# A change to a kernel

A Trainium2 kernel in Tile for eight cores. Each change is traced through the code before it is run; then its result is given, and at the end why.

## The inputs

From the reference program:

~~~python
kernel_name = 'mk_adj_resnorm_d2_adj_r2_4d058d'
~~~

The reference program's inputs, by name, type and shape, before any split over the cores:

~~~text
x: bfloat16 [3327, 256]
adj: bfloat16 [3327, 3327]
L0_gnn_Wks: bfloat16 [8, 256, 64]
L0_gnn_Wqs: bfloat16 [8, 256, 64]
L0_gnn_Wvs: bfloat16 [8, 256, 64]
L0_gnn_Wo: bfloat16 [8, 64, 256]
L1_gnn_W_sa: bfloat16 [256, 256]
L1_gnn_a_sa: bfloat16 [1, 512]
L1_gnn_W_gcnb: bfloat16 [256, 256]
L1_gnn_b_gcnb: bfloat16 [256]
L1_gnn_Wa: bfloat16 [1, 512]
L1_gnn_ba: bfloat16 [1]
L1_gnn_Wb: bfloat16 [1, 512]
L1_gnn_bb: bfloat16 [1]
~~~

## The kernel

This version passes the check below. Parts that the changes do not touch are left out, as marked.

~~~python
import concourse.bass as bass
from concourse import mybir
F32 = mybir.dt.float32
BF = mybir.dt.bfloat16
ACTF = mybir.ActivationFunctionType
ALU = mybir.AluOpType
RG = [list(range(8))]
N = 3327
D = 256
Q = 416
NT = 26
EYE = 1.0078125
EB = 22
LO, HI = 1e-20, 1e30
FE = mybir.ALL_ENGINES
QB = [(0, 128), (128, 128), (256, 128), (384, 32)]
def input_shard_spec():
    return {}
def kernel(tc, ins, outs):
    nc = tc.nc
    x, adj, out = ins["x"], ins["adj"], outs[0]
    Wq, Wk, Wv, Wo = (ins["L0_gnn_W" + s] for s in ("qs", "ks", "vs", "o"))
# ... lines 23 to 25 left out
    with pool as sb, psp as ps, epool as ep:
# ... lines 27 to 30 left out
        xq = sb.tile([128, 3, D], BF, name="xq")
        xq3 = sb.tile([32, D], BF, name="xq3")
        wq = sb.tile([128, 2, 8, 64], BF, name="wq")
        wk = sb.tile([128, 2, 8, 64], BF, name="wk")
        wv = sb.tile([128, 2, 8, 64], BF, name="wv")
        wo = sb.tile([128, 4, D + 8], BF, name="wo")
        xl = sb.tile([128, 2, D], BF, name="xl")
        arow = [(sb, ep)[k // 2].tile([104, 3328], BF, tag=("z", "u")[k // 2], bufs=2, name=f"arow{k}") for k in range(4)]
        arow3 = sb.tile([32, 3328], BF, tag="t3", name="arowl")
        blk = sb.tile([128, 3, 128], BF, name="blk")
        last = (pid * 2911 + 6) // 7 + 415
        def load_w(eng, w, src, h0, h1):
            for c in range(2):
                eng.dma_start(out=w[:, c, h0:h1], in_=src[h0:h1, c * 128:(c + 1) * 128, :].rearrange("h p k -> p h k"))
# ... lines 45 to 52 left out
        def load_adj(k):
            n = 103 if k == 3 else 104
            nc.sync.dma_start(out=arow[k][0:n, 0:N], in_=adj[bass.ds(pid * Q + 104 * k, n), :])
        load_adj(0)
        load_adj(1)
        ident = sb.tile([128, 128], BF, name="ident")
        eyec = sb.tile([128, 128], BF, name="eyec")
        ones = sb.tile([128, 128], BF, name="ones")
        identf = sb.tile([128, 128], F32, name="identf")
        epst = sb.tile([128, 1], F32, name="epst")
        s_all = sb.tile([128, 3, 4, 2], F32, name="s_all")
# ... lines 64 to 73 left out
        mhalf = sb.tile([128, 1], F32, name="mhalf")
        nc.vector.memset(mhalf[:], -0.5)
        warm = sb.tile([128, 1], BF, name="warm")
# ... lines 77 to 79 left out
        sel = sb.tile([128, 2], F32, name="sel")
        sel4 = sb.tile([128, 1], F32, name="sel4")
# ... lines 82 to 84 left out
        def spsum(dt=F32, n=512, name="s"):
            return ps.tile([128, 2, n], dt, tag="s", bufs=3, name=name)
        flip = [0]
        def bank(dt=F32, name="bk"):
            flip[0] ^= 1
            return ps.tile([128, 512 if dt == F32 else 1024], dt, tag=("o", "sm")[flip[0]], bufs=1, name=name)
        def cp(eng, dst, src):
            (eng.copy if eng is nc.scalar else eng.tensor_copy)(dst, src)
# ... lines 93 to 95 left out
        xqT = sb.tile([128, 2, Q], BF, name="xqT")
        xlT = sb.tile([128, 2, D], BF, name="xlT")
# ... lines 98 to 103 left out
        qTs = sb.tile([128, 4, Q], BF, name="qT")
        qT = [qTs[:, p] for p in range(4)]
        kvs = [sb.tile([128, 768], BF, name=f"kvs{p}") for p in range(4)]
        kvs0 = kvs[0]
        kv = sb.tile([128, 4, 8, 768], BF, name="kv")
        kvg = [kv[:, p] for p in range(4)]
        kl = sb.tile([128, 4, D], BF, name="kl")
        vl = sb.tile([128, 4, D], BF, name="vl")
        def proj(dst, w, p, src, n, eng):
            t = bank()
            for c in range(2):
                nc.tensor.matmul(t[:, 0:n], lhsT=w[:, c, 2 * p:2 * p + 2, :].rearrange("p h k -> p (h k)"), rhs=src[:, c, 0:n], start=(c == 0), stop=(c == 1))
            cp(eng, dst, t[:, 0:n])
# ... lines 117 to 125 left out
        def bc(i, dst, src, pat="R p f -> S p R f"):
            incs.append((i, cc.remote_dma_broadcast_einops(dst, src, remote_sem=cc.sems[i], repeat=pat), dst))
# ... lines 128 to 140 left out
        wsa = sb.tile([128, 2, D], BF, name="wsa")
        wgb = sb.tile([128, 2, 258], BF, name="wgb")
        asab = sb.tile([128, 2, D], BF, name="asab")
        w8 = sb.tile([128, 2, 8], BF, name="w8")
        w4, w4l = w8[:, :, 0:4], w8[:, :, 4:8]
        brow = sb.tile([1, 258], BF, name="brow")
# ... lines 147 to 153 left out
        nc.sync.dma_start(out=asab[:].rearrange("p a b -> p (a b)"), in_=ins["L1_gnn_a_sa"][0:1, :].to_broadcast([128, 512]))
        nc.sync.dma_start(out=brow[:, 0:256], in_=ins["L1_gnn_b_gcnb"][:].rearrange("(a b) -> a b", a=1))
        nc.sync.dma_start(out=brow[:, 256:257], in_=ins["L1_gnn_ba"][:].rearrange("(a b) -> a b", a=1))
        nc.sync.dma_start(out=brow[:, 257:258], in_=ins["L1_gnn_bb"][:].rearrange("(a b) -> a b", a=1))
        blk3 = sb.tile([32, 128], BF, name="blk3")
        svT = sb.tile([128, 4, 128], BF, name="svT")
        aT = sb.tile([128, NT, Q], BF, name="aT")
        al = sb.tile([104, 4, 2, 128], BF, name="al")
        def eye(k, eng):
            own = arow[k][:, bass.ds(pidv * Q + 104 * k, 104)]
            nc.vector.tensor_tensor(out=own, in0=own, in1=eyec[0:104, 0:104], op=ALU.max)
            eng.tensor_copy(al[:, k].rearrange("p j (r c) -> p (j r) c", c=32), arow[k][:].rearrange("p (r c) -> p r c", c=Q)[:, :, 384:416])
        def transpose_adj(k, engs, gs=(0, 1, 2)):
            for g in gs:
                pt = bank(BF, "pa")
                ts = list(range(9 * g, min(9 * g + 9, NT)))
                for i, t in enumerate(ts):
                    c0 = (t // 3) * Q + (t % 3) * 128
                    src = arow[k][:, c0:c0 + 128] if t < 24 else al[:, k, t - 24, :]
                    nc.tensor.transpose(pt[:, 104 * i:104 * i + 104], src, ident[0:104, 0:104])
                cp(engs[g], aT[:, ts[0]:ts[-1] + 1, 104 * k:104 * k + 104], pt[:, 0:104 * len(ts)].rearrange("p (a b) -> p a b", b=104))
        ats = sb.tile([128, 4, Q], BF, name="at")
        at = [ats[:, p] for p in range(4)]
        def kT(p, t):
            if t < 24:
                return kvg[p][:, t // 3, (t % 3) * 128:(t % 3) * 128 + 128]
            return kl[:, p, (t - 24) * 128:(t - 24) * 128 + 128]
        def vt(p, t):
            if t < 24:
                return kvg[p][:, t // 3, 384 + (t % 3) * 128:512 + (t % 3) * 128]
            return vl[:, p, (t - 24) * 128:(t - 24) * 128 + 128]
        acc = {}
        es = {}
        def qk(p, t):
            s = spsum(name="sc")
            for h in range(2):
                r = slice(64 * h, 64 * h + 64)
                nc.tensor.matmul(s[:, h, 0:Q], lhsT=kT(p, t)[r, :], rhs=qT[p][r, :], start=True, stop=True)
            e = es[p, t] = ep.tile([128, 2, Q], BF, tag="e", bufs=EB, name="e")
            nc.scalar.activation(e[:], s[:, :, 0:Q], ACTF.Exp, scale=0.125)
        def mask(p, t):
            e = es[p, t]
            nc.vector.tensor_tensor(out=e[:], in0=e[:], in1=aT[:, t:t + 1, :].to_broadcast([128, 2, Q]), op=ALU.mult)
        def av(p, t):
            if t == 0:
                acc[p] = (ps.tile([128, 512], F32, tag="o", bufs=1, name="o"), ps.tile([128, 512], F32, tag="sm", bufs=1, name="sm"))
            v = vt(p, t)
            for h in range(2):
                r = slice(64 * h, 64 * h + 64)
                nc.tensor.matmul(acc[p][0][r, 0:Q], lhsT=v[:, r], rhs=es[p, t][:, h, :], start=(t == 0), stop=(t == NT - 1))
            if t == NT - 1:
                oS = nrm[p] = [ep.tile([128, Q], F32, tag="oS", bufs=1, name="oS")]
                nc.vector.tensor_copy(oS[0][:], acc[p][0][:, 0:Q])
        def sums(p, t):
            for h in range(2):
                g = 32 * h + 64 * (t % 2)
                nc.tensor.matmul(acc[p][1][g:g + 32, 0:Q], lhsT=ones[:, 0:32], rhs=es[p, t][:, h, :], start=(t < 2), stop=(t >= NT - 2), tile_position=(0, g))
            if t == NT - 1:
                smS = ep.tile([128, Q], F32, tag="smS", bufs=1, name="smS")
                nrm[p].append(smS)
                if p < 3:
                    nc.vector.tensor_copy(smS[:], acc[p][1][:, 0:Q])
                else:
                    nc.scalar.copy(smS[:, 0:256], acc[p][1][:, 0:256])
                    nc.vector.tensor_copy(smS[:, 256:Q], acc[p][1][:, 256:Q])
        nrm = {}
        def norm_b(p):
            smS = nrm[p][1]
            st = spsum(name="st")[:, 0, 0:8]
            for b, (q0, n) in enumerate(QB):
                nc.tensor.matmul(st[0:n, 2 * b:2 * b + 2], lhsT=smS[:, q0:q0 + n], rhs=sel[:], start=True, stop=True)
            def post():
                sa = s_all[:, p].rearrange("p a b -> p (a b)")
                nc.vector.tensor_copy(sa[:, 0:6], st[:, 0:6])
                nc.vector.tensor_copy(sa[0:32, 6:8], st[0:32, 6:8])
                rr = ep.tile([128, 8], F32, tag="rr", bufs=2, name="rr")
                nc.vector.reciprocal(rr[:], sa)
                rp = ep.tile([128, 8, 64], F32, tag="rp", bufs=1, name="rp")
                nrm[p].append(rp)
                nc.vector.tensor_copy(rp[:], rr[:].unsqueeze(2).to_broadcast([128, 8, 64]))
            return post if p == 2 else post()
        def norm_c(p):
            oS, smS, rp = nrm[p]
            st = spsum(name="st")
            for b, (q0, n) in enumerate(QB):
                nc.tensor.transpose(st[:, 0, q0:q0 + n], rp[0:n, 2 * b:2 * b + 2, :].rearrange("p a b -> p (a b)"), identf[0:n, 0:n])
            def post():
                nc.vector.tensor_tensor(out=at[p], in0=oS[:], in1=st[:, 0, 0:Q], op=ALU.mult)
            return post if p == 2 else post()
        eye(0, nc.gpsimd)
        transpose_adj(0, (nc.scalar, nc.vector, nc.scalar))
        proj(qT[0], wq, 0, xqT, Q, nc.vector)
        eye(1, nc.gpsimd)
        transpose_adj(1, (nc.vector, nc.scalar, nc.vector))
        for i, inc, dst in incs:
            cc.wait_inc(cc.sems[i], inc, acquire=[dst])
        def xl_t():
            pt = bank(BF)
            for c in range(2):
                for j in range(2):
                    nc.tensor.transpose(pt[:, 256 * c + 128 * j:256 * c + 128 * j + 128], xl[:, j, 128 * c:128 * c + 128], ident[:])
            nc.vector.tensor_copy(xlT[:].rearrange("p a b -> p (a b)"), pt[:, 0:512])
        def mm(out, lhsT, rhs):
            for c in range(2):
                nc.tensor.matmul(out, lhsT=lhsT(c), rhs=rhs(c), start=(c == 0), stop=(c == 1))
        def w2(w, p):
            return lambda c: w[:, c, 2 * p:2 * p + 2, :].rearrange("p h k -> p (h k)")
        def kv_proj(p):
            t = spsum()
            mm(t[:, 0, 0:384], w2(wk, p), lambda c: xqT[:, c, 0:384])
            for b in range(3):
                mm(t[:, 1, 128 * b:128 * b + 128], lambda c: xqT[:, c, 128 * b:128 * b + 128], w2(wv, p))
            nc.vector.tensor_copy(kvs[p][:].rearrange("p (a b) -> p a b", b=384), t[:, :, 0:384])
        def ql_proj(p):
            t = spsum()
            if p:
                mm(t[:, 0, 0:Q], w2(wq, p), lambda c: xqT[:, c, :])
            mm(t[:, 1, 0:256], w2(wk, p), lambda c: xlT[:, c, :])
            for j in range(2):
                mm(t[:, 1, 256 + 128 * j:384 + 128 * j], lambda c: xlT[:, c, 128 * j:128 * j + 128], w2(wv, p))
            if p:
                nc.vector.tensor_copy(qT[p], t[:, 0, 0:Q])
            nc.vector.tensor_copy(kl[:, p, :], t[:, 1, 0:256])
            nc.vector.tensor_copy(vl[:, p, :], t[:, 1, 256:512])
        def eye_t(k, g):
            if g == 0:
                eye(k, nc.gpsimd)
            transpose_adj(k, (nc.vector,) * 3, (g,))
        def send(p):
            bc(p + 1, kvg[p], kvs[p][:])
            i, inc, dst = incs[-1]
            cc.wait_inc(cc.sems[i], inc, acquire=[dst])
        tiles = [(p, t) for p in range(4) for t in range(NT)]
        fill = {0: [xl_t], 2: [lambda: ql_proj(0)],
                7: [lambda: eye_t(2, 0)], 8: [lambda: eye_t(2, 1)], 9: [lambda: eye_t(2, 2)],
# ... lines 289 to 293 left out
        srg = sb.tile([128, 8, 3], F32, name="srg")
        srd = nc.dram_tensor("srd", [256, 1], F32)
        x1d = nc.dram_tensor("x1d", [256, D], BF)
        ex = {}
        def open_x1():
            ex["x1g"] = [ep.tile([128, 8, D], BF, tag="u", bufs=2, name=f"x1g{b}") for b in range(2)] + [sb.tile([128, 8, D], BF, tag="t3", name="x1g2")]
            ex["cm"] = tc.collective(replica_groups=RG, shared_outs=[srg[:], *(g[:] for g in ex["x1g"]), srd[:, :], x1d[:, :]], sems=6)
            ex["cc"] = ex["cm"].__enter__()
        def bcx(i, dst, src, pat="R p f -> S p R f"):
            c = ex["cc"]
            inc = c.remote_dma_broadcast_einops(dst, src, remote_sem=c.sems[i], repeat=pat)
            c.wait_inc(c.sems[i], inc, acquire=[dst])
        masked = [0]
        def masks(hi):
            for i in range(masked[0], min(hi, len(tiles))):
                mask(*tiles[i])
            masked[0] = hi
        wlr = sb.tile([128, 2, 2], F32, name="wlr")
        junk = sb.tile([128, D], F32, name="junk")
        wlf = sb.tile([128, 2, 2], F32, name="wlf")
        wsum = sb.tile([128, 4], F32, name="wsum")
        wof = sb.tile([128, 4, 4], F32, name="wof")
        def small():
            a3 = arow3[:].rearrange("p (r c) -> p r c", c=Q)
            nc.vector.tensor_copy(blk3[:].rearrange("p (r c) -> p r c", c=32), a3[:, bass.ds(pidv // 4 * 4, 4), 384:416])
            g = nc.gpsimd
            for c in range(2):
                for i in range(2):
                    g.tensor_tensor(out=junk[:], in0=wsa[:, c, :], in1=asab[:, i, :], op=ALU.mult)
                    n = D
                    while n > 1:
                        n //= 2
                        o = junk[:, 0:n] if n > 1 else wlr[:, c, i:i + 1]
                        g.tensor_tensor(out=o, in0=junk[:, 0:n], in1=junk[:, n:2 * n], op=ALU.add)
            g.tensor_copy(w4[:, :, 0:2], wlr[:])
            g.memset(w4l, 0.0)
            g.tensor_tensor(out=wlf[:], in0=wlr[:], in1=w4[:, :, 0:2], op=ALU.subtract)
            g.tensor_copy(w4l[:, :, 0:2], wlf[:])
        def small_w():
            pt = spsum(BF, 1024, "pw")
            for c in range(2):
                for p in range(4):
                    nc.tensor.transpose(pt[:, 0, 512 * c + 128 * p:512 * c + 128 * p + 128], wo[:, p, 128 * c:128 * c + 128], ident[:])
            woT = ep.tile([128, 8, 128], BF, tag="rp", bufs=1, name="woT")
            nc.vector.tensor_copy(woT[:].rearrange("p a b -> p (a b)"), pt[:, 0, :])
            return woT
        def small_x(woT):
            t = spsum(name="wx")
            for p in range(5):
                k = 0
                for c in range(2):
                    for w in (w4, w4l):
                        nc.tensor.matmul(t[:, 0, 4 * p:4 * p + 4], lhsT=(woT[:, 4 * c + p, :] if p < 4 else ones[:]), rhs=w[:, c, :], start=(k == 0), stop=(k == 3))
                        k += 1
            nc.vector.tensor_copy(wof[:].rearrange("p a b -> p (a b)"), t[:, 0, 0:16])
# ... lines 349 to 352 left out
        def small_t():
            pt = spsum(BF, 1024, "pa")
            for b in range(3):
                nc.tensor.transpose(pt[:, 0, 128 * b:128 * b + 128], blk[:, b, :], ident[:])
            nc.tensor.transpose(pt[:, 0, 384:416], blk3[:], ident[0:32, 0:32])
            nc.vector.tensor_copy(svT[:].rearrange("p a b -> p (a b)")[:, 0:Q], pt[:, 0, 0:Q])
        counts = [0, 0, 6, 6, 6, 8, 6, 6, 6, 4, 4, 6, 6, 6, 8, 6, 6]
        nxt = 0
        for j, n in enumerate(counts):
            group = tiles[nxt:nxt + n]
            nxt += n
            def scores(lo, hi):
                for i in range(lo, min(hi, len(tiles))):
                    qk(*tiles[i])
                    for f in fill.get(i, ()):
                        f()
# ... lines 369 to 382 left out
        def yp(b):
            return (ya, yb)[b // 2][0:QB[b][1], b % 2, 0:D]
        def y_mm(y, b, first, ps_):
            q0, n = QB[b]
            y = y[0:n, b % 2, 0:D + 8]
            for p in ps_:
                nc.tensor.matmul(y, lhsT=at[p][:, q0:q0 + n], rhs=wo[:, p, :], start=(p == 0), stop=(p == 3))
                if p == 0:
                    nc.tensor.matmul(y[:, 0:D], lhsT=ident[0:n, 0:n], rhs=(xq[:, b, :] if b < 3 else xq3[:]), start=False, stop=False)
                    for c in range(2):
                        nc.tensor.matmul(y[:, D:D + 8], lhsT=xqT[:, c, q0:q0 + n], rhs=w8[:, c, :], start=False, stop=False)
        ok = sb.tile([128, 33], F32, name="ok")
        okb = sb.tile([128, 1], BF, name="okb")
        bad = sb.tile([1, 1], mybir.dt.int32, name="bad")
        sv = s_all[:].rearrange("p a b c -> p (a b c)")
        nc.vector.tensor_scalar(out=ok[:, 0:24], in0=sv, scalar1=LO, scalar2=None, op0=ALU.is_ge)
        nc.vector.scalar_tensor_tensor(out=ok[:, 0:24], in0=sv, scalar=HI, in1=ok[:, 0:24], op0=ALU.is_le, op1=ALU.mult)
        nc.vector.tensor_reduce(out=ok[:, 32:33], in_=ok[:, 0:24], op=ALU.min, axis=mybir.AxisListType.X)
        qk(3, 24)
        qk(3, 25)
        masks(len(tiles))
        for g in (range(90, 98), range(98, 101), range(101, 104)):
            for i in g:
                av(*tiles[i])
            for i in g:
                sums(*tiles[i])
        mv = [sb.tile([128, 4, 2], F32, name=f"mv{i}") for i in range(2)]
        for m in mv:
            nc.vector.memset(m[:], 1.0)
        rs = [sb.tile([128, 4], F32, name=f"rs{i}") for i in range(2)]
        nm = [sb.tile([128, 4], F32, name="nm")]
        x1f = sb.tile([128, 4, D], F32, tag="z", bufs=2, name="x1f")
        x1b = sb.tile([128, 4, D], BF, name="x1b")
        x1l = sb.tile([128, 2, D], BF, name="x1l")
        srl = sb.tile([128, 2], F32, name="srl")
        sx = sb.tile([128, 4, 4], F32, name="sx")
        lr = ep.tile([128, 4, 128], F32, tag="rp2", bufs=1, name="lr")
        x1g = ex["x1g"]
        def ln_stats(k, b, z, n):
            st = ep.tile([128, 6], F32, tag="st", bufs=4, name="st")
            nc.vector.bn_stats(st[0:n, :], z)
            nc.vector.bn_aggr(mv[k][0:n, b, :], st[0:n, :])
        def rstd1(b, n):
            r = rs[1][0:n, b:b + 1]
            nc.vector.tensor_scalar_add(r, mv[1][0:n, b, 1:2], 1e-5)
            nc.gpsimd.tensor_tensor(out=r, in0=r, in1=mhalf[0:n, :], op=ALU.pow)
        def ln_apply(k, d, z, b, n, eng):
            if eng is nc.scalar:
                nc.scalar.activation(d, z, ACTF.Identity, scale=rs[k][0:n, b:b + 1], bias=nm[k][0:n, b:b + 1])
            else:
                eng.tensor_scalar(out=d, in0=z, scalar1=mv[k][0:n, b, 0:1], scalar2=rs[k][0:n, b:b + 1], op0=ALU.subtract, op1=ALU.mult)
        nc.scalar.activation(warm[:], epst[:], ACTF.Sqrt)
        oS, smS = nrm[3]
        st = ps.tile([128, 512], F32, tag="sm", bufs=1, name="st")
        QF = (0, 128, 256, 288)
        fp = spsum(name="fp")
        ya = spsum(name="ya")
        yb = spsum(name="yb")
        y_mm(ya, 0, True, range(3))
        for b, q0 in enumerate(QF):
            nc.tensor.matmul(st[:, Q + 2 * b:Q + 2 * b + 2], lhsT=smS[:, q0:q0 + 128], rhs=sel[:], start=True, stop=True)
        y_mm(ya, 1, True, range(3))
        y_mm(yb, 3, True, range(3))
        rr = ep.tile([128, 8], F32, tag="rr", bufs=2, name="rr")
        nc.vector.reciprocal(rr[:], st[:, Q:Q + 8])
        rp = ep.tile([128, 8, 64], F32, tag="rp", bufs=1, name="rp")
        nc.vector.tensor_copy(rp[:], rr[:].unsqueeze(2).to_broadcast([128, 8, 64]))
        nc.vector.tensor_scalar(out=ok[:, 24:32], in0=st[:, Q:Q + 8], scalar1=LO, scalar2=None, op0=ALU.is_ge)
        nc.vector.scalar_tensor_tensor(out=ok[:, 24:32], in0=st[:, Q:Q + 8], scalar=HI, in1=ok[:, 24:32], op0=ALU.is_le, op1=ALU.mult)
        nc.vector.tensor_reduce(out=okb[:], in_=ok[:, 24:33], op=ALU.min, axis=mybir.AxisListType.X)
        for b, q0 in enumerate(QF):
            nc.tensor.transpose(st[:, q0:q0 + 128], rp[:, 2 * b:2 * b + 2, :].rearrange("p a b -> p (a b)"), identf[:])
        y_mm(yb, 2, True, range(3))
        nc.tensor.matmul(fp[0:1, 0, 0:1], lhsT=okb[:], rhs=ones[:, 0:1], start=True, stop=True)
        def at3(b):
            q0, n = QB[b]
            nc.vector.tensor_tensor(out=at[3][:, q0:q0 + n], in0=oS[:, q0:q0 + n], in1=st[:, q0:q0 + n], op=ALU.mult)
        def stats0(b):
            n = QB[b][1]
            ln_stats(0, b, yp(b), n)
        def rstd0():
            r = rs[0][:]
            nc.scalar.activation(r, mv[0][:, :, 1], ACTF.Sqrt, bias=epst[:])
            t = ep.tile([128, 4, 4], F32, tag="st2", bufs=1, name="t")
            mu = mv[0][:, :, 0].unsqueeze(1).to_broadcast([128, 4, 4])
            nc.vector.tensor_tensor(out=t[:], in0=wsum[:].unsqueeze(2).to_broadcast([128, 4, 4]), in1=mu, op=ALU.mult)
            for k, op in ((0, ALU.subtract), (4, ALU.add)):
                lo = D + k
                nc.vector.tensor_tensor(out=t[:, :, 0:2], in0=ya[:, :, lo:lo + 4].rearrange("p b i -> p i b"), in1=t[:, :, 0:2], op=op)
                nc.vector.tensor_tensor(out=t[:, :, 2], in0=yb[:, 0, lo:lo + 4], in1=t[:, :, 2], op=op)
                nc.vector.tensor_tensor(out=t[0:32, :, 3], in0=yb[0:32, 1, lo:lo + 4], in1=t[0:32, :, 3], op=op)
            nc.vector.reciprocal(r, r)
            nc.vector.tensor_tensor(out=sx[:], in0=t[:], in1=r.unsqueeze(1).to_broadcast([128, 4, 4]), op=ALU.mult)
            nc.vector.scalar_tensor_tensor(out=nm[0][:], in0=mv[0][:, :, 0], scalar=-1.0, in1=r, op0=ALU.mult, op1=ALU.mult)
        def fallback():
            top = sb.tile([128, 2, Q], F32, tag="t2", name="top")[:]
            fb = sb.tile([128, 2, 2, Q], F32, tag="z", bufs=2, name="fb")
            sm, mb = fb[:, 0], fb[:, 1]
            bias = ep.tile([128, 1, Q], F32, tag="e", bufs=EB, name="bias")
            e = ep.tile([128, 2, Q], BF, tag="e", bufs=EB, name="fe")
            mx = ep.tile([128, 4], F32, tag="rr", bufs=2, name="mx")
            mxr = ep.tile([128, 4, 128], F32, tag="rp", bufs=1, name="mxr")
            tp, o, den = yb, acc[3][0], st
            qc = ep.tile([128, 1, Q], BF, tag="e", bufs=EB, name="qc")
            kc = ep.tile([128, 2, 128], BF, tag="e", bufs=EB, name="kc")
            def masked_scores(p, t):
                if isinstance(t, tuple):
                    r, b = t
                    src = kv[:, bass.ds(p, 1), bass.ds(r, 1), :].rearrange("p a r (c n) -> p (a r c) n", c=2)
                    nc.scalar.copy(kc[:], src[:, :, 128 * b:128 * b + 128])
                    a = aT[:, bass.ds(r * 3 + b, 1), :]
                else:
                    for i, w in enumerate((kl, vl)):
                        nc.scalar.copy(kc[:, i:i + 1, :], w[:, bass.ds(p, 1), 128 * (t - 24):128 * (t - 24) + 128])
                    a = aT[:, t:t + 1, :]
                for h in range(2):
                    r = slice(64 * h, 64 * h + 64)
                    nc.tensor.matmul(ya[:, h, 0:Q], lhsT=kc[r, 0, :], rhs=qc[r, 0, :], start=True, stop=True)
                nc.vector.tensor_scalar(out=bias[:], in0=a, scalar1=-1.0, scalar2=10.24, op0=ALU.add, op1=ALU.mult)
                nc.vector.scalar_tensor_tensor(out=bias[:], in0=bias[:], scalar=1e30, in1=bias[:], op0=ALU.mult, op1=ALU.min)
                nc.vector.tensor_tensor(out=sm, in0=ya[:, :, 0:Q], in1=bias[:].to_broadcast([128, 2, Q]), op=ALU.add)
            def largest(p, t):
                masked_scores(p, t)
                nc.vector.tensor_tensor(out=top, in0=top, in1=sm, op=ALU.max)
            def attend(p, t, first=False, last_=False):
                masked_scores(p, t)
                nc.vector.tensor_tensor(out=sm, in0=sm, in1=mb, op=ALU.subtract)
                nc.scalar.activation(e[:], sm, ACTF.Exp, scale=0.125)
                for h in range(2):
                    r = slice(64 * h, 64 * h + 64)
                    nc.tensor.matmul(o[r, 0:Q], lhsT=kc[:, 1, r], rhs=e[:, h, :], start=first, stop=last_)
                for h in range(2):
                    r = slice(64 * h, 64 * h + 64)
                    nc.tensor.matmul(den[r, 0:Q], lhsT=ones[:, 0:64], rhs=e[:, h, :], start=first, stop=last_)
            with tc.For_i(0, 4) as p:
                nc.vector.memset(top, -3e38)
# ... lines 519 to 524 left out
                for h in range(2):
                    for b, q0 in enumerate(QF):
                        nc.tensor.transpose(tp[:, 0, 128 * b:128 * b + 128], top[:, h, q0:q0 + 128], identf[:])
                    nc.vector.tensor_reduce(out=mx[:], in_=tp[:, 0, :].rearrange("p (a b) -> p a b", b=128), op=ALU.max, axis=mybir.AxisListType.X)
                    nc.vector.tensor_copy(mxr[:], mx[:].unsqueeze(2).to_broadcast([128, 4, 128]))
                    for b, q0 in enumerate(QF):
                        nc.tensor.transpose(tp[:, 1, q0:q0 + 128], mxr[:, b, :], identf[:])
                    nc.vector.tensor_copy(mb[:, h, :], tp[:, 1, 0:Q])
                attend(p, 24, first=True)
                with tc.For_i(0, 8) as r:
                    for b in range(3):
                        attend(p, (r, b))
                attend(p, 25, last_=True)
                nc.vector.reciprocal(top[:, 0, :], den[:, 0:Q])
                nc.vector.tensor_tensor(out=ats[:, bass.ds(p, 1), :], in0=o[:, 0:Q].unsqueeze(1), in1=top[:, 0:1, :], op=ALU.mult)
            for b in range(4):
                y_mm((ya, yb)[b // 2], b, True, range(4))
        for b in range(4):
            at3(b)
        y_mm(ya, 0, False, (3,))
        y_mm(ya, 1, False, (3,))
        y_mm(yb, 2, False, (3,))
        y_mm(yb, 3, False, (3,))
        nc.vector.tensor_scalar(out=bad[:], in0=fp[0:1, 0, 0:1], scalar1=127.5, scalar2=None, op0=ALU.is_lt)
        for b in range(4):
            stats0(b)
        rstd0()
        def keep_warm(k):
            for i in range(k):
                nc.tensor.matmul(fp[:, 1, 0:Q], lhsT=ones[:], rhs=xqT[:, 0, :], start=True, stop=True)
        keep_warm(6)
        flag = nc.values_load(bad[0:1, 0:1], engines=FE, skip_runtime_bounds_check_because="a comparison gives 0 or 1")
        with tc.If(flag != 0, preferred_fallthrough_block=False):
            fallback()
            for b in range(4):
                stats0(b)
            rstd0()
        def apply0(b, eng):
            n = QB[b][1]
            ln_apply(0, x1b[0:n, b, :], yp(b), b, n, eng)
        slp = ps.tile([128, 512], F32, tag="sm", bufs=1, name="slp")
        keep_warm(2)
        apply0(0, nc.scalar)
        nc.vector.tensor_copy(lr[:], sx[:, 0, :].unsqueeze(2).to_broadcast([128, 4, 128]))
        apply0(1, nc.vector)
        bcx(0, srg[:], sx[:, 1, 0:3])
        bcx(2, x1g[0][:], x1b[:, 0, :])
        bcx(1, srd[:, :], sx[0:32, 1, 3:4], "R p f -> S (R p) f")
        bcx(3, x1g[1][:], x1b[:, 1, :])
        apply0(2, nc.scalar)
        apply0(3, nc.vector)
        nc.scalar.activation(warm[:], epst[:], ACTF.Exp)
        bcx(4, x1g[2][:], x1b[:, 2, :])
        bcx(5, x1d[:, :], x1b[0:32, 3, :], "R p f -> S (R p) f")
        ex["cm"].__exit__(None, None, None)
        nc.sync.dma_start(out=srl[:], in_=srd[:, :].rearrange("(j p) f -> p (j f)", p=128))
        nc.sync.dma_start(out=x1l[:], in_=x1d[:, :].rearrange("(j p) f -> p j f", p=128))
        for b, (q0, n) in enumerate(QB):
            nc.tensor.transpose(slp[:, q0:q0 + n], lr[0:n, b, :], identf[0:n, 0:n])
        keep_warm(4)
# ... lines 585 to 587 left out
        def x1t(t):
            return x1g[t % 3][:, t // 3, :] if t < 24 else x1l[:, t - 24, :]
        order = [3 * r + b for b in range(3) for r in range(8)] + [24, 25]
        cl = sb.tile([128, 1, Q], BF, name="cl")
        nc.scalar.activation(cl[:, 0, :], slp[:, 0:Q], ACTF.Exp, scale=-0.01)
        def x1_res(b):
            n = QB[b][1]
            ln_apply(0, x1f[0:n, b, :], yp(b), b, n, nc.scalar)
        es = {}
        ets = []
        for g in range(NT // 2):
            a, b = order[2 * g:2 * g + 2]
            et = ep.tile([128, 2, Q], BF, tag="e", bufs=EB, name="et")
            es[a], es[b] = et[:, 0, :], et[:, 1, :]
            ets.append(et)
        POOL_E = (3, 5, 6, 8, 9, 11, 12)
        e1s = [ep.tile([128, 2, Q], BF, tag="e", bufs=EB, name="e1") for k in range(5)]
        def pre(g, eng):
            a, b = order[2 * g:2 * g + 2]
            eng.tensor_tensor(out=ets[g][:], in0=aT[:, a:b + 1:b - a, :], in1=cl[:].to_broadcast([128, 2, Q]), op=ALU.mult)
        for g in POOL_E:
            pre(g, nc.gpsimd)
        for g in range(3):
            pre(g, nc.vector)
        nsr = sb.tile([128, 26], F32, name="nsr")
        dsr = sb.tile([128, 26], F32, name="dsr")
        aA = spsum(name="aA")
        for i, t in enumerate(order):
            for c in range(2):
                nc.tensor.matmul(aA[:, c, 0:Q], lhsT=x1t(t)[:, 128 * c:128 * c + 128], rhs=aT[:, t, :], start=(i == 0), stop=(i == NT - 1))
        gA = sb.tile([128, 2, Q], BF, name="gA")
        gE = sb.tile([128, 2, Q], BF, name="gE")
        sES = sb.tile([128, Q], F32, name="sES")
        rden = sb.tile([128, 4], F32, name="rden")
        gate = sb.tile([128, 4, 2], F32, name="gate")
        t2 = sb.tile([128, 4, D], F32, tag="t2", name="t2")
        z2 = sb.tile([128, 4, D], F32, tag="z", bufs=2, name="z2")
        ob = sb.tile([128, 4, D], BF, name="ob")
        PARTS = [(0, 256, (0, 1)), (256, 160, (2, 3))]
        aE = {}
        sE = {}
        def att(part, tt):
            q0, n, _ = PARTS[part]
            if part not in aE:
                aE[part] = spsum(name="aE")
                sE[part] = ps.tile([128, 512], F32, tag=("o", "sm")[part], bufs=1, name="sE")
            for i in tt:
                t = order[i]
                for c in range(2):
                    nc.tensor.matmul(aE[part][:, c, 0:n], lhsT=x1t(t)[:, 128 * c:128 * c + 128], rhs=es[t][:, q0:q0 + n], start=(i == 0), stop=(i == NT - 1))
                if i % 4 == 3 or i == NT - 1:
                    for k in range(i - i % 4, i + 1):
                        q = 32 * (k % 4)
                        nc.tensor.matmul(sE[part][q:q + 32, 0:n], lhsT=ones[:, 0:32], rhs=es[order[k]][:, q0:q0 + n], start=(k < 4), stop=(k >= NT - 4), tile_position=(0, q))
        def conv(b):
            q0, n = QB[b]
            fb = spsum(name="fb")[0:n, 0, 0:258]
            for c in range(2):
                nc.tensor.matmul(fb, lhsT=gA[:, c, q0:q0 + n], rhs=wgb[:, c, :], start=(c == 0), stop=False)
            nc.tensor.matmul(fb, lhsT=ones[0:1, 0:n], rhs=brow[:], start=False, stop=True)
            g = gate[0:n, b, :]
            nc.vector.tensor_tensor(out=g, in0=fb[:, 256:258], in1=sx[0:n, 2:4, b], op=ALU.add)
            nc.scalar.activation(g, g, ACTF.Tanh, scale=0.5)
            nc.gpsimd.tensor_scalar(out=g, in0=g, scalar1=0.5, scalar2=0.5, op0=ALU.mult, op1=ALU.add)
            nc.scalar.activation(t2[0:n, b, :], fb[:, 0:D], ACTF.Copy, scale=gate[0:n, b, 1:2])
        def prep(part):
            q0, n, _ = PARTS[part]
            nc.scalar.copy(sES[:, q0:q0 + n], sE[part][:, 0:n])
            nc.vector.tensor_copy(gE[:, 0, q0:q0 + n], aE[part][:, 0, 0:n])
            nc.vector.tensor_copy(gE[:, 1, q0:q0 + n], aE[part][:, 1, 0:n])
        fa = {}
        def mix(b):
            q0, n = QB[b]
            f = fa[b] = spsum(name="fa")
            nc.tensor.matmul(f[0:n, 1, 0:1], lhsT=sES[:, q0:q0 + n], rhs=sel4[:], start=True, stop=True)
            for c in range(2):
                nc.tensor.matmul(f[0:n, 0, 0:D], lhsT=gE[:, c, q0:q0 + n], rhs=wsa[:, c, :], start=(c == 0), stop=(c == 1))
        def out1(b):
            n = QB[b][1]
            f = fa[b]
            rd = rden[0:n, b:b + 1]
            nc.vector.tensor_scalar_add(rd, f[0:n, 1, 0:1], 1e-5)
            nc.vector.reciprocal(rd, rd)
            nc.vector.tensor_tensor(out=rd, in0=rd, in1=gate[0:n, b, 0:1], op=ALU.mult)
            z = z2[0:n, b, :]
            nc.vector.scalar_tensor_tensor(out=z, in0=f[0:n, 0, 0:D], scalar=rd, in1=t2[0:n, b, :], op0=ALU.mult, op1=ALU.add)
            nc.scalar.activation(z, z, ACTF.Tanh, scale=0.5)
        def out2(b):
            n = QB[b][1]
            z = z2[0:n, b, :]
            nc.vector.scalar_tensor_tensor(out=z, in0=z, scalar=0.5, in1=x1f[0:n, b, :], op0=ALU.mult, op1=ALU.add)
            ln_stats(1, b, z, n)
        def out3(b):
            n = QB[b][1]
            rstd1(b, n)
            ln_apply(1, ob[0:n, b, :], z2[0:n, b, :], b, n, nc.vector)
        og = kv[:, 1].rearrange("p r (b d) -> p r b d", b=3)
        od = nc.dram_tensor("od", [256, D], BF)
        def send_out(b):
            c = occ
            dst, src, pat = (og[:, :, b, :], ob[:, b, :], "R p f -> S p R f") if b < 3 else (od[:, :], ob[0:32, 3, :], "R p f -> S (R p) f")
            inc = c.remote_dma_broadcast_einops(dst, src, remote_sem=c.sems[b], repeat=pat)
            c.wait_inc(c.sems[b], inc, acquire=[dst])
        def store(b):
            if b < 3:
                r7 = out[7 * Q + 128 * b:7 * Q + 128 * b + 128, :]
                nc.sync.dma_start(out=out[0:7 * Q, :].rearrange("(r q) d -> r q d", q=Q)[:, 128 * b:128 * b + 128, :].rearrange("r q d -> q r d"), in_=og[:, 0:7, b, :])
                nc.sync.dma_start(out=r7, in_=og[:, 7, b, :])
            else:
                nc.scalar.dma_start(out=out[0:7 * Q, :].rearrange("(r q) d -> r q d", q=Q)[:, 384:416, :], in_=od[0:224, :].rearrange("(r q) d -> r q d", q=32))
                nc.scalar.dma_start(out=out[7 * Q + 384:N, :], in_=od[224:255, :])
        nc.scalar.activation(nsr[:, 0:24], srg[:].rearrange("p r b -> p (r b)"), ACTF.Copy, scale=-1.0)
        nc.scalar.activation(dsr[:, 0:24], srg[:].rearrange("p r b -> p (r b)"), ACTF.Exp, scale=-0.01)
        with tc.collective(replica_groups=RG, shared_outs=[og, od[:, :]], sems=4) as occ:
            for i, t in enumerate(order):
                if i == 22:
                    nc.scalar.activation(nsr[:, 24:26], srl[:], ACTF.Copy, scale=-1.0)
                    nc.scalar.activation(dsr[:, 24:26], srl[:], ACTF.Exp, scale=-0.01)
                if i % 2 == 0:
                    e1t = e1s[i // 2 % 5]
                nc.scalar.activation(e1t[:, i % 2, :], slp[:, 0:Q], ACTF.Exp, bias=nsr[:, t:t + 1], scale=-1.0)
                nc.vector.tensor_scalar(out=es[t], in0=es[t], scalar1=dsr[:, t:t + 1], scalar2=None, op0=ALU.mult)
                if i % 2 == 1:
                    g = i // 2 + 3
                    if g < NT // 2 and g not in POOL_E:
                        pre(g, nc.vector)
                    nc.vector.tensor_tensor(out=ets[i // 2][:], in0=ets[i // 2][:], in1=e1t[:], op=ALU.min)
                if 9 <= i < 13:
                    x1_res(i - 9)
                if i == 17:
                    nc.scalar.copy(gA[:, 0, :], aA[:, 0, 0:Q])
                    nc.scalar.copy(gA[:, 1, :], aA[:, 1, 0:Q])
                if i in (19, 21, 23, 25):
                    k = (i - 19) // 2
                    att(0, range(5 * k, 5 * k + 5))
                    conv(k)
            att(0, range(20, NT))
            prep(0)
            att(1, range(0, 4))
            mix(0)
            mix(1)
            out1(0)
            out1(1)
            out2(0)
            out2(1)
            out3(0)
            send_out(0)
            store(0)
            out3(1)
            send_out(1)
            store(1)
            att(1, range(4, NT))
            prep(1)
            mix(3)
            mix(2)
            out1(3)
            out1(2)
            out2(3)
            out2(2)
            out3(3)
            send_out(3)
            store(3)
            out3(2)
            send_out(2)
            store(2)
        sched.__exit__(None, None, None)
~~~

## The check

Each version is built for the chip and then run in the instruction-level simulator with its race detector on. The run must end, and the outputs must be finite and agree with the reference within bounds. A version can fail by a data race, a semaphore race, a deadlock, NaN or inf, wrong values, a read of memory that it has not written, or a refusal by the build. The simulator fills memory that was never written with NaN and refuses most reads of bytes that still belong to an earlier tile. Tile gives a tile its slot at its first write; tiles of one tag take their slots in the order in which the code first writes them, while other ready work may be reordered; a deadlock over slots is found when the kernel is built. The race detector takes semaphore waits and drains, with what follows from them, as order. Queue order serves between TensorE's matmuls and transposes, except in the row-tile case below; on another engine it does not order a compute instruction's write after an earlier compute instruction's read, whatever the distance. It also counts as data races, when nothing orders them, two engines on one PSUM bank and 32-partition quadrant, reads included; two matmuls from different row tiles of one tiling mode into one bank and quadrant; and two Pool instructions in which different Q7 cores both read or both write the same 16 partitions, the cores being counted from each operand's start partition. A wait on an engine's compute instruction covers its earlier compute instructions. Most reads of SBUF or PSUM bytes last written under another tensor's name are refused, padding included.

## Change 1, to the kernel above

~~~diff
--- before.py
+++ after.py
@@ -422,10 +422,6 @@
             st = ep.tile([128, 6], F32, tag="st", bufs=4, name="st")
             nc.vector.bn_stats(st[0:n, :], z)
             nc.vector.bn_aggr(mv[k][0:n, b, :], st[0:n, :])
-        def rstd1(b, n):
-            r = rs[1][0:n, b:b + 1]
-            nc.vector.tensor_scalar_add(r, mv[1][0:n, b, 1:2], 1e-5)
-            nc.gpsimd.tensor_tensor(out=r, in0=r, in1=mhalf[0:n, :], op=ALU.pow)
         def ln_apply(k, d, z, b, n, eng):
             if eng is nc.scalar:
                 nc.scalar.activation(d, z, ACTF.Identity, scale=rs[k][0:n, b:b + 1], bias=nm[k][0:n, b:b + 1])
@@ -619,68 +615,89 @@
         gE = sb.tile([128, 2, Q], BF, name="gE")
         sES = sb.tile([128, Q], F32, name="sES")
         rden = sb.tile([128, 4], F32, name="rden")
-        gate = sb.tile([128, 4, 2], F32, name="gate")
+        gate = sb.tile([128, 2, 4], F32, name="gate")
+        nc.vector.memset(gate[:], 0.0)
+        nc.vector.memset(rden[:], 1.0)
         t2 = sb.tile([128, 4, D], F32, tag="t2", name="t2")
         z2 = sb.tile([128, 4, D], F32, tag="z", bufs=2, name="z2")
         ob = sb.tile([128, 4, D], BF, name="ob")
-        PARTS = [(0, 256, (0, 1)), (256, 160, (2, 3))]
+        PARTS = [(0, 256), (256, 160)]
         aE = {}
         sE = {}
-        def att(part, tt):
-            q0, n, _ = PARTS[part]
-            if part not in aE:
-                aE[part] = spsum(name="aE")
-                sE[part] = ps.tile([128, 512], F32, tag=("o", "sm")[part], bufs=1, name="sE")
-            for i in tt:
+        fb = {}
+        fa = {}
+        def att(part, lo, hi, sums_):
+            q0, n = PARTS[part]
+            for i in range(lo, hi):
                 t = order[i]
                 for c in range(2):
                     nc.tensor.matmul(aE[part][:, c, 0:n], lhsT=x1t(t)[:, 128 * c:128 * c + 128], rhs=es[t][:, q0:q0 + n], start=(i == 0), stop=(i == NT - 1))
-                if i % 4 == 3 or i == NT - 1:
-                    for k in range(i - i % 4, i + 1):
-                        q = 32 * (k % 4)
-                        nc.tensor.matmul(sE[part][q:q + 32, 0:n], lhsT=ones[:, 0:32], rhs=es[order[k]][:, q0:q0 + n], start=(k < 4), stop=(k >= NT - 4), tile_position=(0, q))
+            for k in range(*sums_):
+                q = 32 * (k % 4)
+                nc.tensor.matmul(sE[part][q:q + 32, 0:n], lhsT=ones[:, 0:32], rhs=es[order[k]][:, q0:q0 + n], start=(k < 4), stop=(k >= NT - 4), tile_position=(0, q))
+        def open_part(part):
+            aE[part] = spsum(name="aE")
+            sE[part] = ps.tile([128, 512], F32, tag=("o", "sm")[part], bufs=1, name="sE")
         def conv(b):
             q0, n = QB[b]
-            fb = spsum(name="fb")[0:n, 0, 0:258]
-            for c in range(2):
-                nc.tensor.matmul(fb, lhsT=gA[:, c, q0:q0 + n], rhs=wgb[:, c, :], start=(c == 0), stop=False)
-            nc.tensor.matmul(fb, lhsT=ones[0:1, 0:n], rhs=brow[:], start=False, stop=True)
-            g = gate[0:n, b, :]
-            nc.vector.tensor_tensor(out=g, in0=fb[:, 256:258], in1=sx[0:n, 2:4, b], op=ALU.add)
-            nc.scalar.activation(g, g, ACTF.Tanh, scale=0.5)
-            nc.gpsimd.tensor_scalar(out=g, in0=g, scalar1=0.5, scalar2=0.5, op0=ALU.mult, op1=ALU.add)
-            nc.scalar.activation(t2[0:n, b, :], fb[:, 0:D], ACTF.Copy, scale=gate[0:n, b, 1:2])
+            f = fb[b // 2][0:n, b % 2, 0:D]
+            for c in range(2):
+                nc.tensor.matmul(f, lhsT=gA[:, c, q0:q0 + n], rhs=wgb[:, c, 0:D], start=(c == 0), stop=False)
+            nc.tensor.matmul(f, lhsT=ones[0:1, 0:n], rhs=brow[:, 0:D], start=False, stop=True)
+        def gates_mm():
+            g = fb[0][:, 0, 264:272]
+            for b, (q0, n) in enumerate(QB):
+                o = g[0:n, 2 * b:2 * b + 2]
+                for c in range(2):
+                    nc.tensor.matmul(o, lhsT=gA[:, c, q0:q0 + n], rhs=wgb[:, c, 256:258], start=(c == 0), stop=False)
+                nc.tensor.matmul(o, lhsT=ones[0:1, 0:n], rhs=brow[:, 256:258], start=False, stop=True)
+        def gates():
+            g = fb[0][:, 0, 264:272].rearrange("p (b i) -> p i b", i=2)
+            nc.vector.tensor_tensor(out=gate[:, :, 0:3], in0=g[:, :, 0:3], in1=sx[:, 2:4, 0:3], op=ALU.add)
+            nc.vector.tensor_tensor(out=gate[0:32, :, 3], in0=g[0:32, :, 3], in1=sx[0:32, 2:4, 3], op=ALU.add)
+            nc.scalar.activation(gate[:], gate[:], ACTF.Tanh, scale=0.5)
+            nc.vector.tensor_scalar(out=gate[:], in0=gate[:], scalar1=0.5, scalar2=0.5, op0=ALU.mult, op1=ALU.add)
+        def gated(b):
+            n = QB[b][1]
+            nc.scalar.activation(t2[0:n, b, :], fb[b // 2][0:n, b % 2, 0:D], ACTF.Copy, scale=gate[0:n, 1, b:b + 1])
         def prep(part):
-            q0, n, _ = PARTS[part]
-            nc.scalar.copy(sES[:, q0:q0 + n], sE[part][:, 0:n])
-            nc.vector.tensor_copy(gE[:, 0, q0:q0 + n], aE[part][:, 0, 0:n])
+            q0, n = PARTS[part]
+            nc.scalar.copy(gE[:, 0, q0:q0 + n], aE[part][:, 0, 0:n])
             nc.vector.tensor_copy(gE[:, 1, q0:q0 + n], aE[part][:, 1, 0:n])
-        fa = {}
+            nc.vector.tensor_copy(sES[:, q0:q0 + n], sE[part][:, 0:n])
         def mix(b):
             q0, n = QB[b]
-            f = fa[b] = spsum(name="fa")
-            nc.tensor.matmul(f[0:n, 1, 0:1], lhsT=sES[:, q0:q0 + n], rhs=sel4[:], start=True, stop=True)
-            for c in range(2):
-                nc.tensor.matmul(f[0:n, 0, 0:D], lhsT=gE[:, c, q0:q0 + n], rhs=wsa[:, c, :], start=(c == 0), stop=(c == 1))
-        def out1(b):
-            n = QB[b][1]
-            f = fa[b]
-            rd = rden[0:n, b:b + 1]
-            nc.vector.tensor_scalar_add(rd, f[0:n, 1, 0:1], 1e-5)
-            nc.vector.reciprocal(rd, rd)
-            nc.vector.tensor_tensor(out=rd, in0=rd, in1=gate[0:n, b, 0:1], op=ALU.mult)
-            z = z2[0:n, b, :]
-            nc.vector.scalar_tensor_tensor(out=z, in0=f[0:n, 0, 0:D], scalar=rd, in1=t2[0:n, b, :], op0=ALU.mult, op1=ALU.add)
-            nc.scalar.activation(z, z, ACTF.Tanh, scale=0.5)
-        def out2(b):
-            n = QB[b][1]
-            z = z2[0:n, b, :]
-            nc.vector.scalar_tensor_tensor(out=z, in0=z, scalar=0.5, in1=x1f[0:n, b, :], op0=ALU.mult, op1=ALU.add)
-            ln_stats(1, b, z, n)
-        def out3(b):
-            n = QB[b][1]
-            rstd1(b, n)
-            ln_apply(1, ob[0:n, b, :], z2[0:n, b, :], b, n, nc.vector)
+            f = fa[b // 2]
+            for c in range(2):
+                nc.tensor.matmul(f[0:n, b % 2, 0:D], lhsT=gE[:, c, q0:q0 + n], rhs=wsa[:, c, :], start=(c == 0), stop=(c == 1))
+        def den(b):
+            q0, n = QB[b]
+            nc.tensor.matmul(fa[b // 2][0:n, b % 2, D:D + 1], lhsT=sES[:, q0:q0 + n], rhs=sel4[:], start=True, stop=True)
+        def out_a(part):
+            r = rden[:, 2 * part:2 * part + 2]
+            for b in (2 * part, 2 * part + 1):
+                n = QB[b][1]
+                nc.vector.tensor_scalar_add(rden[0:n, b:b + 1], fa[part][0:n, b % 2, D:D + 1], 1e-5)
+            nc.vector.reciprocal(r, r)
+            nc.vector.tensor_tensor(out=r, in0=r, in1=gate[:, 0, 2 * part:2 * part + 2], op=ALU.mult)
+            for b in (2 * part, 2 * part + 1):
+                n = QB[b][1]
+                z = z2[0:n, b, :]
+                nc.vector.scalar_tensor_tensor(out=z, in0=fa[part][0:n, b % 2, 0:D], scalar=rden[0:n, b:b + 1], in1=t2[0:n, b, :], op0=ALU.mult, op1=ALU.add)
+                nc.scalar.activation(z, z, ACTF.Tanh, scale=0.5)
+        def out_b(part):
+            for b in (2 * part, 2 * part + 1):
+                n = QB[b][1]
+                z = z2[0:n, b, :]
+                nc.vector.scalar_tensor_tensor(out=z, in0=z, scalar=0.5, in1=x1f[0:n, b, :], op0=ALU.mult, op1=ALU.add)
+                ln_stats(1, b, z, n)
+            r = rs[1][:, 2 * part:2 * part + 2]
+            nc.vector.tensor_scalar_add(r, mv[1][:, 2 * part:2 * part + 2, 1], 1e-5)
+            nc.gpsimd.tensor_tensor(out=r, in0=r, in1=mhalf[:].to_broadcast([128, 2]), op=ALU.pow)
+            for b in (2 * part, 2 * part + 1):
+                n = QB[b][1]
+                ln_apply(1, ob[0:n, b, :], z2[0:n, b, :], b, n, nc.vector)
+                send_out(b)
         og = kv[:, 1].rearrange("p r (b d) -> p r b d", b=3)
         od = nc.dram_tensor("od", [256, D], BF)
         def send_out(b):
@@ -703,8 +720,9 @@
                 if i == 22:
                     nc.scalar.activation(nsr[:, 24:26], srl[:], ACTF.Copy, scale=-1.0)
                     nc.scalar.activation(dsr[:, 24:26], srl[:], ACTF.Exp, scale=-0.01)
-                if i % 2 == 0:
-                    e1t = e1s[i // 2 % 5]
+                    nc.scalar.copy(gA[:, 0, :], aA[:, 0, 0:Q])
+                    nc.scalar.copy(gA[:, 1, :], aA[:, 1, 0:Q])
+                e1t = e1s[i // 2 % 5]
                 nc.scalar.activation(e1t[:, i % 2, :], slp[:, 0:Q], ACTF.Exp, bias=nsr[:, t:t + 1], scale=-1.0)
                 nc.vector.tensor_scalar(out=es[t], in0=es[t], scalar1=dsr[:, t:t + 1], scalar2=None, op0=ALU.mult)
                 if i % 2 == 1:
@@ -714,40 +732,43 @@
                     nc.vector.tensor_tensor(out=ets[i // 2][:], in0=ets[i // 2][:], in1=e1t[:], op=ALU.min)
                 if 9 <= i < 13:
                     x1_res(i - 9)
-                if i == 17:
-                    nc.scalar.copy(gA[:, 0, :], aA[:, 0, 0:Q])
-                    nc.scalar.copy(gA[:, 1, :], aA[:, 1, 0:Q])
-                if i in (19, 21, 23, 25):
-                    k = (i - 19) // 2
-                    att(0, range(5 * k, 5 * k + 5))
-                    conv(k)
-            att(0, range(20, NT))
+            open_part(0)
+            att(0, 0, 13, (0, 12))
+            fb[0] = spsum(name="fb")
+            conv(0)
+            gates_mm()
+            conv(1)
+            gates()
+            gated(0)
+            gated(1)
+            att(0, 13, NT, (12, NT))
             prep(0)
-            att(1, range(0, 4))
+            open_part(1)
+            att(1, 0, 8, (0, 0))
+            fa[0] = spsum(name="fa")
             mix(0)
             mix(1)
-            out1(0)
-            out1(1)
-            out2(0)
-            out2(1)
-            out3(0)
-            send_out(0)
+            den(0)
+            den(1)
+            out_a(0)
+            out_b(0)
+            fb[1] = spsum(name="fb")
+            conv(2)
+            conv(3)
+            gated(2)
+            gated(3)
             store(0)
-            out3(1)
-            send_out(1)
             store(1)
-            att(1, range(4, NT))
+            att(1, 8, 13, (0, 12))
+            att(1, 13, NT, (12, NT))
             prep(1)
+            fa[1] = spsum(name="fa")
+            mix(2)
             mix(3)
-            mix(2)
-            out1(3)
-            out1(2)
-            out2(3)
-            out2(2)
-            out3(3)
-            send_out(3)
+            den(2)
+            den(3)
+            out_a(1)
+            out_b(1)
             store(3)
-            out3(2)
-            send_out(2)
             store(2)
         sched.__exit__(None, None, None)
~~~

### Trace

1. Hunks in order.
 - `rstd1` is removed; its job moves into `out_b`.
 - `gate` becomes `[128, 2, 4]`, and `gate` and `rden` get memsets.
 - `PARTS` holds pairs. `att` takes `lo, hi, sums_`; `open_part` creates `aE` (tag "s") and `sE` (tags "o", "sm").
 - `conv` writes only 256 columns of `fb[b // 2]`, bank `b % 2`. `gates_mm` writes columns 264:272 of `fb[0]` bank 0; `gates` reads them.
 - `prep` swaps engines. `mix` and `den` share `fa[b // 2]`. `out_a` and `out_b` work by part, and `out_b` calls `send_out`.
 - The gA copies move from i = 17 to i = 22; `e1t` is set every trip. The main sequence is rewritten, sends now in order 0, 1, 2, 3.

2. Is `rstd1` still called? Its only printed caller was `out3`, removed too. `PARTS[part]` unpacks into two in both `att` and `prep`, matching the pairs. `out_b` names `send_out` before its definition, but the first call lies inside the `with ... as occ` block, after `def send_out`. The names resolve.

3. `e1t = e1s[i // 2 % 5]`: i = 0, 1 give 0; i = 12, 13 give 6 % 5 = 1; i = 24, 25 give 12 % 5 = 2. Both trips of a pair get the same tile as before. The "e" tag still holds 13 + 5 = 18 of 22.

4. Tag "s" has three slots of two banks. First writes before the loop: `ya`, `yb`, `fp`, then `aA`. `fp` ends with its last `keep_warm` (three lines after it are left out and unchanged). `ya` and `yb` are read through `yp` by `x1_res`, i = 9..12. So `aA` takes fp's slot, call it C; `aE[0]` takes A from ya, `fb[0]` takes B from yb.
 The fourth, `aE[1]`, needs C (or B after the gated reads). C's readers are the gA copies at i = 22, which precede the whole new block and depend only on the 52 aA matmuls, issued earlier. Next `fa[0]` needs B, released after `gates()` and `gated(1)`, or A after `prep(0)`; both stand earlier in the code. `fb[1]` takes the other. `fa[1]` is first written after `out_a(0)` and `gated(3)` have their place in the code, so a slot comes free without anything later. At most three are live: `aE[1]`, `fa[0]`, `fb[1]`. No slot cycle.

5. Tags "o" and "sm": `sE[0]` follows `acc[3][0]`, whose last readers are `at3` and the fallback. `sE[1]` follows `slp`, last read by the activation at i = 25. Its first write is now in `att(1, 8, 13, (0, 12))`, well after. Closed.

6. Sum coverage. Part 0: k = 0..11, then 12..25. Part 1: `(0, 0)` none, then 0..11, then 12..25. Start holds for k = 0..3, one per strip q = 0, 32, 64, 96. Stop holds for k = 22..25, strips 64, 96, 0, 32. Each strip opens and closes once. aE trips are 0..12 + 13..25 and 0..7 + 8..12 + 13..25, so 26 each. Every `es[t]` received its min in the loop, before any `att`.

7. Do groups sharing a bank clobber one another? The PSUM page of the Trainium skill says `first_mm` clears the bits of the bank in the written quadrants but not the data. In fb[0] bank 0, conv(0) runs start, add, add-and-stop on 0:256; only then does `gates_mm` open b = 0 on 264:266, closing it before b = 1 on 266:268, and so on. No group is open when another starts, so 0:256 keeps its data. conv(1) uses bank 1. In `fa`, `mix(0)` is closed before `den(0)` starts at column 256, and bank 1 likewise. Width: 272 and 257 columns fit in 512.

8. Row tiles: the bias matmul has K = 1 and the others K = 128, all starting at partition 0. The K = 1 matmuls all lie on the same first row tile, and K = 128 is another tiling mode, so the stated fault, different row tiles of one mode, is not formed.

9. Gate layout. `"p (b i) -> p i b"` with i = 2 takes column 2b + i to `[i, b]`. i = 0 is wgb column 256, formerly `gate[..., 0:1]`, the rd factor; `out_a` uses `gate[:, 0, ...]`. i = 1 goes to `gated` as `gate[0:n, 1, b:b + 1]`, matching the old scale. `sx[:, 2:4, 0:3]` has shape [128, 2, 3], like the output, and its axes are already (i, b). The operands are one PSUM and one SBUF tensor, legal for VectorE.

10. Unwritten rows. For b = 3 only 32 rows of PSUM are written, and the second add reads `g[0:32, :, 3]`. `gate[32:128, :, 3]` would be NaN for the whole-tile Tanh, but `memset(gate[:], 0.0)` writes it. The first add reads b = 0..2, each with n = 128. For `reciprocal(r, r)` in part 1, `rden[32:128, 3]` was set to 1.0. The full-height read `mv[1][:, 2:4, 1]` covers rows 32..127 of b = 3, which `nc.vector.memset(m[:], 1.0)` wrote. `sx` is written whole.

11. The Pool pow: `r` is [128, 2], `mhalf[:].to_broadcast([128, 2])` repeats a written [128, 1] value, all in SBUF. Both operands start at partition 0, so each Q7 core stays on its own 16 partitions; the same instruction form was used per block earlier. `ln_apply(1, ...)` needs `mv[1]` and `rs[1]` at column b, both filled for its part.

12. z2 and x1f: `out_a` writes `z2[0:n, b]` before `out_b` reads it. x1f was written at i = 9..12. t2 for b = 0, 1 comes from `gated(0)` and `gated(1)`, ahead of `out_a(0)`; b = 2, 3 ahead of `out_a(1)`. `prep(1)` fills gE and sES 256:416 before `mix(2)`, `mix(3)` and `den`.

13. Could the sends block? `send_out(0)` and `send_out(1)` each broadcast and wait on their own `c.sems[b]`. All eight cores issue 0, 1, 2, 3 alike, and the data for send 1 needs nothing from a peer's later send. `store(0)` and `store(1)` follow both waits; their regions `og[:, :, 0]` and `og[:, :, 1]` are disjoint from later broadcasts. `store(3)` reads `od` after `send_out(3)`. Each semaphore has one increment set and one wait.

14. Engine conflicts: gates on VectorE, gated on ScalarE and matmuls on fb[0] bank 0 meet in one tile and bank, where dependencies are kept per bank. `prep` reads bank 0 of aE on ScalarE and bank 1 on VectorE. sE is a separate bank.

15. Weighing: no fault found. The riskiest new access is the whole-tile work on column b = 3, closed by the memsets of `gate`, `rden` and `mv[1]`; next is the shared bank of `gates_mm`, closed by its groups opening after conv(0)'s `stop=True`. The forecast is that this version passes.

Verdict before the run: it passes the check (chance of passing: 88 in 100).

### Result

The version passed the check.

## Why change 1 passed

A near version read memory that it had not written, or went out of bounds:

~~~text
concourse.bass_interp.WorkerFailure: Worker process crashed during simulation: 1 (exit code 1), 2 (exit code 1), 3 (exit code 1), 4 (exit code 1), 5 (exit code 1), 6 (exit code 1), 7 (exit code 1), 8 (exit code 1)
Worker 1 raised RuntimeError: Attempt to read data for sbuf tensor gate_2177 (id: 236) accessed memory that's partially uninitialized
(The other workers' errors are in this exception's `raised`, and on stderr.)
~~~

From that version to this one:

~~~diff
--- before.py
+++ after.py
@@ -617,4 +617,6 @@
         rden = sb.tile([128, 4], F32, name="rden")
         gate = sb.tile([128, 2, 4], F32, name="gate")
+        nc.vector.memset(gate[:], 0.0)
+        nc.vector.memset(rden[:], 1.0)
         t2 = sb.tile([128, 4, D], F32, tag="t2", name="t2")
         z2 = sb.tile([128, 4, D], F32, tag="z", bufs=2, name="z2")
@@ -674,5 +676,7 @@
         def out_a(part):
             r = rden[:, 2 * part:2 * part + 2]
-            nc.vector.tensor_scalar_add(r, fa[part][:, :, D], 1e-5)
+            for b in (2 * part, 2 * part + 1):
+                n = QB[b][1]
+                nc.vector.tensor_scalar_add(rden[0:n, b:b + 1], fa[part][0:n, b % 2, D:D + 1], 1e-5)
             nc.vector.reciprocal(r, r)
             nc.vector.tensor_tensor(out=r, in0=r, in1=gate[:, 0, 2 * part:2 * part + 2], op=ALU.mult)
~~~

The likeliest break was whole-tile work on column b = 3, since `QB[3]` is `(384, 32)`. The adds in `gates()` write `gate[:, :, 0:3]` and `gate[0:32, :, 3]`. `nc.scalar.activation(gate[:], gate[:], ACTF.Tanh, scale=0.5)` then reads all 128 partitions, including two values on each of partitions 32 to 127. `nc.vector.memset(gate[:], 0.0)` writes those first.

The near version lacked that memset. Its message, that a read of `gate` accessed partially uninitialized memory, fits the Tanh, likely the first read to touch those rows.

The same edit cured a second read. The near version's `tensor_scalar_add(r, fa[part][:, :, D], 1e-5)` would, in part 1, have read PSUM rows 32 to 127 of bank 1 at column `D`, which `den(3)` does not write. That was not run, the crash coming earlier. Here the add takes `[0:n, b % 2, D:D + 1]`, and `memset(rden[:], 1.0)` supplies the remaining rows for `reciprocal(r, r)`. `mv[1]`, read at full height in `out_b`, is filled by `nc.vector.memset(m[:], 1.0)`.

The deciding rule is the check's: memory never written is NaN and most reads of it are refused, as the near version's read of `gate` was. The old `gate[0:n, b, :]` stayed inside written rows.

On a chip. No chip run of this version is shown, and a pass in the simulator leaves that open.

The trace in hindsight. The forecast was right, and step 10 decided it by closing `gate`, `rden` and `mv[1]` row by row.

Step 5 is false in "whose last readers are `at3` and the fallback": `at3` reads `oS` and `st`, while `acc[3][0]` is read by `tensor_copy(oS[0][:], acc[p][0][:, 0:Q])` and by the fallback. Both come before `sE[0]`, so the closure stands.

Step 13 is false in "each broadcast and wait on their own": `wait_inc` by default executes nothing; later accesses of the buffer in `acquire=[dst]`, here the stores' reads, wait for the count.

The result settles, for the build, the slots of tag "s" and, for the simulator, the bank shared by `conv(0)` and `gates_mm` and the broadcast Pool `pow`.

To carry over. When per-block operations with `[0:n]` are merged into whole-tile ones and the last block has fewer rows, check for every operand, PSUM sources included, which line writes the remaining rows before the first full-height read.
